# A change to a kernel

A Trainium2 kernel in raw Bass. Each change is traced through the code before it is run; then its result is given, and at the end why.

## The inputs

From the reference program:

~~~python
kernel_name = 'mk_gnn_preln_d2_gnn_r32_d9e01e'
~~~

The reference program's inputs, by name, type and shape:

~~~text
x: float32 [3125, 64]
src: int32 [103125]
dst: int32 [103125]
edge_attr_16: float32 [103125, 16]
edge_type_8: int32 [103125]
edge_weight1: float32 [103125, 1]
L0_gnn_weight: float32 [8, 64, 64]
L0_gnn_h_bias: float32 [64]
L0_gnn_loop_weight: float32 [64, 64]
L1_gnn_weights: float32 [5, 64, 128]
L1_gnn_biases: float32 [5, 64]
L1_gnn_edge_ws: float32 [5, 128, 16]
L1_gnn_edge_bs: float32 [5, 128]
L1_gnn_atts: float32 [5, 2, 128]
~~~

## The kernel

This version passes the check below. Parts that the changes do not touch are left out, as marked.

~~~python
from contextlib import ExitStack, contextmanager
import concourse.bass as bass
from concourse import mybir
ALU = mybir.AluOpType
ACT = mybir.ActivationFunctionType
AX = mybir.AxisListType.X
F32 = mybir.dt.float32
BF16 = mybir.dt.bfloat16
I32 = mybir.dt.int32
U16 = mybir.dt.uint16
P = 128
N, D = 3125, 64
NB = (N + P - 1) // P
NPAD = NB * P
NFULL = N // P
NREST = N - NFULL * P
E = 103125
R = 8
EF = 16
LAYERS, HEADS = 5, 2
NEG_SLOPE = 0.2
LN_EPS = 1e-5
BIG = 1e30
TE, KE = 125, 11
GE = E // (TE * KE)
BUF3 = 3
assert GE * TE * KE == E and GE % BUF3 == 0
G = 8
NG = 104
NT = NG * G
SL = NT * P
GS = G * P
assert NT >= (E + (P - 1) * NB) // P + 1
TURN = 26
NIT = NG // TURN
assert NIT * TURN == NG
NRB = G
TURNS = 4
W_PAY = EF + 4
UNITS = W_PAY // TURNS
ACC = 100
PER_BANK = 5
BANK = 512
NBANK = NB // PER_BANK
EA1 = EF + 1
LOOP = D + HEADS * EA1
XC = HEADS * D + 2 * HEADS
LB = 8
LH = LB // 2
PER_LAYER = 216
FILL_ROWS = SL // P // 16
SB = (NB + 3) // 4
HB = ((NB + 7) // 8, (NB + 3) // 8)
TC = (NT + P - 1) // P
CHUNKS = [(c, min(P, NT - c * P)) for c in range(TC)]
NODE_BATCHES = [(b, min(4, NB - b)) for b in range(0, NB, 4)]
class Order:
    def __init__(self, eng, sem):
        self.eng, self.sem, self.base, self.n = eng, sem, 0, 0
    def step(self, ins):
        self.n += 1
        ins.then_inc(self.sem, 1)
    def settle(self):
        self.eng.wait_ge(self.sem, self.base + self.n)
    def link(self, ins):
        self.step(ins)
        self.settle()
    @contextmanager
    def loop(self, count, per):
        base, n = self.base, self.n
        with self.eng.Fori(0, count) as i:
            self.base, self.n = base + n + i * per, 0
            yield i
            assert self.n == per, (self.n, per)
        self.base, self.n = base, n + count * per
def build_gnn(nc, x, src, dst, edge_attr_16, edge_type_8, edge_weight1, L0_gnn_weight, L0_gnn_h_bias,
              L0_gnn_loop_weight, L1_gnn_weights, L1_gnn_biases, L1_gnn_edge_ws, L1_gnn_edge_bs, L1_gnn_atts, out):
    def dram(name, shape, dt=F32):
        return nc.dram_tensor(name, shape, dt, kind="Internal").ap()
# ... lines 80 to 83 left out
    ce_dram = dram("ce_dram", [LAYERS, P, HEADS * NT])
# ... lines 85 to 89 left out
    with ExitStack() as ctx:
        def sb(name, shape, dt=F32, where=ctx):
            return where.enter_context(nc.sbuf_tensor(name, shape, dt))
        def sem(name):
            return ctx.enter_context(nc.semaphore(name))
        ps = ctx.enter_context(nc.psum_tensor("ps", [P, 8, BANK], F32))
        ident = sb("ident", [P, P])
        iota_row = sb("iota_row", [P, P])
        iota_col = sb("iota_col", [P, 1])
        ones = sb("ones", [P, P])
        zeros = sb("zeros", [P, BANK])
        gate = sb("gate", [P, 1], I32)
        gate2 = sb("gate2", [P, 1])
        gate_act = sb("gate_act", [P, 2])
        x_res = sb("x_res", [P, NB, D])
        h_sb = sb("h_sb", [P, NB, D])
# ... lines 106 to 109 left out
        lone = sb("lone", [P, NB])
        tile0 = sb("tile0", [P, NB])
        mean = sb("mean", [P, NB])
        var = sb("var", [P, NB])
        w_ext = sb("w_ext", [D, LAYERS, XC])
        edge_w = sb("edge_w", [HEADS * EA1, LAYERS, D])
        bias_out = sb("bias_out", [P, LAYERS, D])
        att_bias = sb("att_bias", [P, LAYERS, HEADS])
        with ExitStack() as prep:
            rows16 = sb("rows16", [GE, 2, KE * TE], U16, prep)
# ... lines 120 to 130 left out
            before = sb("before", [P, P], F32, prep)
# ... lines 132 to 155 left out
                same = sb("same", [TE, BUF3, KE, TE], BF16, stage)
        idx_stage = sb("idx_stage", [P, TURN * G], I32)
        ring = sb("ring", [P, TURN * G * P])
        ring0 = ring[:, 0:TURN * G * D].rearrange("p (t c) -> p t c", c=D)
        left_over = ring[:, TURN * G * D:]
        back_size = 2 * P * W_PAY
        back = left_over[0:NG, 0:back_size].rearrange("p (q c) -> p q c", q=2)
# ... lines 163 to 205 left out
        with ExitStack() as zero:
            node_terms = sb("node_terms", [P, NB, 4], F32, zero)
            loop_w = sb("loop_w", [P, NB, HEADS], F32, zero)
            s_src3 = sb("s_src3", [P, 3, HEADS, NB], BF16, zero)
            sj_part = sb("sj_part", [P, HEADS, LH * G], F32, zero)
            slot_vals = sb("slot_vals", [P, HEADS, NT], F32, zero)
            picked_n = sb("picked_n", [P, HEADS * NT], F32, zero)
            with ExitStack() as nodes:
                xt_sb = sb("xt_sb", [P, NB, HEADS * D], F32, nodes)
            filled = sb("filled", [P, GS, 4], F32, zero)
            with ExitStack() as stage:
                s_src = sb("s_src", [P, 2, HEADS, NB], F32, stage)
                hT_l = sb("hT_l", [D, NPAD], F32, stage)
            with ExitStack() as stage:
                lo_hot_n = sb("lo_hot_n", [P, LB, GS], BF16, stage)
                hi_hot_n = sb("hi_hot_n", [P, LB, G * NB], BF16, stage)
# ... lines 222 to 227 left out
                sums_in = sb("sums_in", [P, 2, G, ACC], F32, stage)
            with ExitStack() as stage:
                sums = sb("sums", [P, NB, ACC], F32, stage)
                sumsT = sb("sumsT", [HEADS * EA1, NPAD], F32, stage)
        loop_vals = picked_n[:].rearrange("p (h t) -> p h t", h=HEADS)
        sj_picked = picked_n[:, 0:LH * G * HEADS * NB].rearrange("p (q u h b) -> p q u h b", q=LH, u=G, h=HEADS)
        tmp_nodes = picked_n[:, 0:NB * D].rearrange("p (b d) -> p b d", d=D)
        scores, running, total = scores_all[:], run_total[:, 0], run_total[:, 1]
        consts_ready = sem("consts_ready")
        dve_steps = sem("dve_steps")
        act_steps = sem("act_steps")
        pe_steps = sem("pe_steps")
        pool_steps = sem("pool_steps")
        prep_over = sem("prep_over")
        slots_tiled = sem("slots_tiled")
        edges_in = sem("edges_in")
        x_in = sem("x_in")
        rows_out = sem("rows_out")
# ... lines 246 to 259 left out
        looked_up = sem("looked_up")
        pos_ready = sem("pos_ready")
        back_in = [sem(f"back_in{q}") for q in range(2)]
        back_used = sem("back_used")
        ea_out = [sem(f"ea_out{q}") for q in range(2)]
        staged = sem("staged")
        gathered = [sem(f"gathered{j}") for j in range(TURN)]
        sums_ready = sem("sums_ready")
        sums_used = sem("sums_used")
        hT_turned = sem("hT_turned")
        w0_in = sem("w0_in")
        h_ready = sem("h_ready")
        loop_done = sem("loop_done")
        acc_read = sem("acc_read")
        back_packed = sem("back_packed")
        back_turned = sem("back_turned")
        block_ready = sem("block_ready")
        row_cols_ready = sem("row_cols_ready")
        tiles_ready = sem("tiles_ready")
        tiles_iota = sem("tiles_iota")
        proj_done = sem("proj_done")
        tab0_out = sem("tab0_out")
        tab0_staged = sem("tab0_staged")
        off_ready = sem("off_ready")
        var_ready = sem("var_ready")
        std_ready = sem("std_ready")
        w1_in = sem("w1_in")
# ... lines 287 to 295 left out
        ce_filled = sem("ce_filled")
        ce_out = sem("ce_out")
        ce_in = sem("ce_in")
        xt_back = sem("xt_back")
        hT_ready = [sem(f"hT_ready{q}") for q in range(2)]
# ... lines 301 to 316 left out
        xt_copied = sem("xt_copied")
# ... lines 318 to 333 left out
        wturned = sem("wturned")
        wcopied = sem("wcopied")
        ea_in = [sem(f"ea_in{q}") for q in range(2)]
        sums_copied = sem("sums_copied")
        sums_turned = sem("sums_turned")
        sumsT_ready = sem("sumsT_ready")
        edge_out_done = sem("edge_out_done")
        out_done = sem("out_done")
        init_out = sem("init_out")
        payload_free = sem("payload_free")
        x_done = sem("x_done")
# ... lines 345 to 351 left out
        def by_tile(line):
            whole = (NT // P) * P * P
            return (line[0:whole].rearrange("(c t e) -> t c e", t=P, e=P),
                    line[whole:SL].rearrange("(t e) -> t e", e=P))
        def bank(b, rows, cols, start=0):
            return ps[0:rows, b, start:start + cols]
        def acc_all(c0, c1):
            return ps[:, 0:NBANK, 0:PER_BANK * ACC].rearrange("p k (b c) -> p k b c", c=ACC)[:, :, :, c0:c1]
        @block.gpsimd
        def _(pool):
            order = Order(pool, pool_steps)
            nc.gpsimd.iota(iota_row[:], [[1, P]], base=0, channel_multiplier=0,
                           allow_small_or_imprecise_dtypes=True)
            nc.gpsimd.iota(iota_col[:], [[1, 1]], base=0, channel_multiplier=1,
                           allow_small_or_imprecise_dtypes=True)
            nc.gpsimd.iota(spare_row[:], [[P, NB]], base=SL, channel_multiplier=1,
                           allow_small_or_imprecise_dtypes=True)
            nc.gpsimd.memset(ones[:], 1.0)
            nc.gpsimd.memset(ones16[:], 1.0)
            nc.gpsimd.memset(zeros[:], 0.0)
            nc.gpsimd.memset(zeros16[:], 0.0)
            order.step(nc.gpsimd.memset(gate[:], 0))
            nc.gpsimd.memset(empty_slots[:], 0.0)
            nc.gpsimd.memset(x_res[:, NFULL, :], 0.0).then_inc(consts_ready, 1)
            pool.wait_ge(init_out, 32)
            def arrived(semaphore, value):
                pool.wait_ge(semaphore, value)
                order.settle()
                order.step(nc.gpsimd.tensor_tensor(gate[:], gate[:], gate[:], ALU.add))
            with order.loop(GE // BUF3, BUF3) as i:
                for q in range(BUF3):
                    arrived(pos_ready, i * BUF3 + q + 1)
                    for k in range(KE):
                        pool.indirect_dma_start(
                            slots, bass.IndirectOffsetOnAxis(ap=pos[:, q, k:k + 1], axis=0),
                            payload[:, q, k * W_PAY:(k + 1) * W_PAY], None).then_inc(scat[q], 16)
            pool.wait_ge(prep_over, 1)
            nc.gpsimd.iota(iota_tile[:], [[1, G], [G, NG]], base=0, channel_multiplier=0,
                           allow_small_or_imprecise_dtypes=True).then_inc(tiles_iota, 1)
            def gather(table, ring_rows, it):
                for j in range(TURN):
                    arrived(staged, it * TURN + j + 1)
                    for t in range(j * G, (j + 1) * G):
                        pool.indirect_dma_start(
                            ring_rows[:, t, :], None, table,
                            bass.IndirectOffsetOnAxis(ap=idx_stage[:, t:t + 1], axis=0),
                        ).then_inc(gathered[j], 16)
            pool.wait_ge(tab0_out, 16 * (NB + 1))
            with order.loop(NIT, TURN) as i:
                gather(tab0_rows, ring0, i)
            with order.loop(LAYERS, 2 + NG) as l:
                arrived(fill_ready, l + 1)
                for b in range(NB):
                    pool.indirect_dma_start(
                        fill_dram, bass.IndirectOffsetOnAxis(ap=start_row[:, b:b + 1], axis=0),
                        node_terms[:, b, :], None).then_inc(fill_out, 16)
                arrived(tab1_out, l * 16 + 16)
                with order.loop(NIT, TURN) as i:
                    gather(tab1, ring_rows, (l + 1) * NIT + i)
        @block.sync
        def _(sp):
# ... lines 413 to 454 left out
            sp.wait_ge(w1_zeroed, 1)
            sp.dma_start(w_ext[:, :, 0:HEADS * D], L1_gnn_weights.rearrange("l i o -> i l o")).then_inc(w1_in, 16)
            sp.dma_start(edge_nat[:], L1_gnn_edge_ws.rearrange("l c f -> c l f")).then_inc(w1_in, 16)
            sp.dma_start(bias_out[:], L1_gnn_biases.rearrange("l c -> (l c)").partition_broadcast(P)).then_inc(w1_in, 16)
            with nc.allow_non_contiguous_dma(reason="small weights, turned"):
                sp.dma_start(edge_bias[:], L1_gnn_edge_bs.rearrange("l c -> c l")).then_inc(w1_in, 16)
                for h in range(HEADS):
                    for side in range(2):
                        sp.dma_start(att[h * D:(h + 1) * D, :, side * HEADS + h],
                                     L1_gnn_atts[:, h, side * D:(side + 1) * D].rearrange("l c -> c l")).then_inc(w1_in, 16)
                    for l in range(LAYERS):
                        sp.dma_start(edge_w[h * EA1:h * EA1 + EF, l, :],
                                     L1_gnn_edge_ws[l, h * D:(h + 1) * D, :].rearrange("c f -> f c")).then_inc(w1_in, 16)
                    sp.dma_start(edge_w[h * EA1 + EF:(h + 1) * EA1, :, :],
                                 L1_gnn_edge_bs[:, h * D:(h + 1) * D].unsqueeze(0)).then_inc(w1_in, 16)
            sp.wait_ge(edge_att_ready, 1)
            for k in range(G):
                sp.dma_start(edge_att8[k * EF:(k + 1) * EF, k, :], edge_att[:]).then_inc(edge_att8_in, 16)
            sp.wait_ge(keys_ready, 1)
            whole, left = by_tile(lo_dram)
# ... lines 475 to 479 left out
            def load_features(turns, i, j):
                sp.wait_ge(ea_used, turns * TURN + j + 1)
                sp.dma_start(ea_in_sb[:, j % 2, :],
                             ea_dram[:, bass.ds(i * (TURN * G * EF) + j * G * EF, G * EF)]).then_inc(ea_in[j % 2], 16)
# ... lines 484 to 495 left out
            with sp.Fori(0, LAYERS) as l:
                with sp.Fori(0, NG // LB) as i:
                    for q in range(LB // 2):
                        if q == 0:
                            sp.wait_ge(s_src_ready, l + 1)
                            sp.wait_ge(xt_copied, l * SB + SB)
                        sp.wait_ge(sj_read, l * NG + i * LB + 2 * q + 2)
                        pair = slice(2 * q, 2 * q + 2)
                        sp.dma_start(lo_hot_n[:, pair, :],
# ... lines 505 to 517 left out
        def _(pe):
# ... lines 519 to 575 left out
            def project(b):
                pe.wait_ge(block_ready, b + 1)
                nc.tensor.matmul(bank(7, P, R * D), hT_block[:], w_types[:],
                                 start=True, stop=True).then_inc(proj_done, 1)
# ... lines 580 to 583 left out
            def turn_lines(columns, b0, done):
                for c, rows in CHUNKS:
                    mm = nc.tensor.transpose(bank(b0 + c // 4, rows, P, (c % 4) * P), columns[:, c * P:c * P + rows], ident[:])
                mm.then_inc(done, 1)
            def turn_rows(columns, b0, done):
                for u in range(G):
                    mm = nc.tensor.transpose(bank(b0 + u // 4, NG, P, (u % 4) * P), columns[:, u * NG:(u + 1) * NG], ident[:])
                mm.then_inc(done, 1)
            def arrived(semaphore, value, b):
                pe.wait_ge(semaphore, value)
                nc.tensor.matmul(bank(b, P, 1), zeros[:, 0:P], zeros[:, 0:1], start=True, stop=True)
            columns_of = back.rearrange("g q (e w) -> g q w e", w=W_PAY)
            pe.wait_ge(prep_over, 1)
            with pe.Fori(0, NRB // 2) as i:
# ... lines 598 to 605 left out
            def zero_acc(waits):
                pe.wait_ge(acc_read, waits)
                for k in range(NBANK):
                    mm = nc.tensor.matmul(bank(k, P, PER_BANK * ACC), zeros[:, 0:P], zeros[:, 0:PER_BANK * ACC],
                                          start=True, stop=True)
                mm.then_inc(sums_used, 2)
            def edge_products(i, j):
                q = j % 2
                pe.wait_ge(ea_in[q], i * (8 * TURN) + (j // 2 + 1) * 16)
                nc.tensor.transpose(bank(5, P, P, q * P), ea_in_sb[:, q, :], ident[:]).then_inc(ea_back_turned, 1)
                arrived(ea_turned_ready, i * TURN + j + 1, 6)
                nc.tensor.matmul(bank(6, P, G * LAYERS * HEADS, q * P), ea_turned[:, q, :],
                                 edge_att8[:].rearrange("p k c -> p (k c)"), start=True, stop=True).then_inc(ce_done, 1)
            def add_up(onehot, sums_in, turn, i):
                for j in range(TURN):
                    q = j % 2
                    width = sums_in.shape[3]
                    if width == D:
                        edge_products(i, j)
                    _, offs = nc.values_load_multi_w_load_instructions(
                        tile_off[0:1, bass.ds(i * (TURN * G) + j * G, G)], engines=[mybir.EngineType.PE],
                        min_val=0, max_val=(NBANK - 1) * BANK + (PER_BANK - 1) * ACC)
                    pe.wait_ge(sums_ready, turn * TURN + j + 1)
                    for u in range(G):
                        mm = nc.tensor.matmul(
                            ps[:].rearrange("p k c -> p (k c)")[:, bass.ds(offs[u], width)],
                            onehot[:, q, u, :], sums_in[:, q, u, :],
                            start=False, stop=True, skip_group_check=True)
                    mm.then_inc(sums_used, 1)
# ... lines 635 to 655 left out
            pe.wait_ge(tiles_ready, 1)
            with pe.Fori(0, NIT) as i:
                add_up(onehot0, sums0, i, i)
            with pe.Fori(0, LAYERS) as l:
                arrived(h_ready, l + 2, 5)
                for n, (b0, nb) in enumerate(NODE_BATCHES):
                    if n >= 2:
                        arrived(hT_ready[n % 2], (l + 1) * HB[n % 2] + n // 2, 5 + n % 2)
                    for b in range(b0, b0 + nb):
                        mm = nc.tensor.transpose(bank(5 + n % 2, D, P, (b - b0) * P), h_sb[:, b, :], ident[:])
                    mm.then_inc(hT_turned, 1)
                for q in range(2):
                    arrived(hT_ready[q], (l + 2) * HB[q], 4)
                layer_w = w_ext[:, bass.ds(l, 1), :].rearrange("i o c -> i (o c)")
                for b in range(NB):
                    mm = nc.tensor.matmul(bank(4, P, 2 * HEADS, b * 2 * HEADS), hT_l[:, b * P:(b + 1) * P],
                                          layer_w[:, HEADS * D:XC], start=True, stop=True)
                mm.then_inc(at_done, 1)
                for n, (b0, nb) in enumerate(NODE_BATCHES):
                    if n >= 4:
# ... lines 676 to 690 left out
                                                      s_src3[:, k, :, :].rearrange("p h b -> p (h b)"),
                                                      start=(k == 0), stop=(k == 2))
                        mm.then_inc(sj_done, 1)
                arrived(vals_ready, l + 1, 0)
                for h in range(HEADS):
                    turn_rows(slot_vals[:, h, :], 2 * h, vals_turned)
                for r in range(5):
# ... lines 698 to 717 left out
                                     start=True, stop=True)
                with pe.Fori(0, NIT) as i:
                    add_up(onehot[:], sums_in[:], (l + 1) * NIT + i, i)
                for n in range(NB):
                    if n == 0:
                        arrived(sums_copied, l + 1, 5)
                    if n >= 8 and n % 4 == 0:
                        arrived(sumsT_ready, l * SB + n // 4 - 1, 5 + (n // 4) % 2)
                    mm = nc.tensor.transpose(bank(5 + (n // 4) % 2, HEADS * EA1, P, (n % 4) * P),
                                             sums[:, n, D:LOOP], ident[:])
                    if n % 4 == 3 or n == NB - 1:
                        mm.then_inc(sums_turned, 1)
                arrived(sumsT_ready, (l + 1) * SB, 0)
                for b in range(NB):
                    mm = nc.tensor.matmul(bank(b // 8, P, D, (b % 8) * D), sumsT[:, b * P:(b + 1) * P],
                                          edge_w[:, bass.ds(l, 1), :].rearrange("k o c -> k (o c)"),
                                          start=True, stop=True)
                mm.then_inc(edge_out_done, 1)
        @block.vector
        def _(dve):
            order = Order(dve, dve_steps)
            V = nc.vector
# ... lines 740 to 753 left out
            def layernorm(x_sums, h_out, centred, n):
                order.link(V.tensor_reduce(mean[:], x_sums[:], AX, ALU.add))
                order.link(V.tensor_scalar(mean[:], mean[:], -1.0 / D, None, ALU.mult))
                order.link(V.tensor_tensor(centred, x_sums[:], mean[:].unsqueeze(2).to_broadcast([P, NB, D]), ALU.add))
                order.link(V.tensor_tensor(h_out[:], centred, centred, ALU.mult))
                order.link(V.tensor_reduce(var[:], h_out[:], AX, ALU.add))
                V.tensor_scalar(var[:], var[:], 1.0 / D, LN_EPS, ALU.mult, ALU.add).then_inc(var_ready, 1)
                dve.wait_ge(std_ready, n)
                order.link(V.reciprocal(var[:], var[:]))
                order.link(V.tensor_tensor(centred, centred, var[:].unsqueeze(2).to_broadcast([P, NB, D]), ALU.mult))
                last = V.tensor_scalar(h_out[:], centred, 0.0, None, ALU.max)
                if n == 1:
                    last.then_inc(h_ready, 1)
                else:
                    order.link(last)
# ... lines 769 to 778 left out
            def edge_onehots(g, q):
                V.tensor_tensor(lo_hot[:, q, :, :], iota16[0:TE, :].unsqueeze(1).to_broadcast([TE, KE, P]),
                                edge_parts[:, 0, bass.ds(g, 1), :].rearrange("e o k -> e (o k)")
                                .unsqueeze(2).to_broadcast([TE, KE, P]), ALU.is_equal)
                return V.tensor_tensor(hi_hot[:, q, :, :], iota16[0:TE, 0:NB].unsqueeze(1).to_broadcast([TE, KE, NB]),
                                       edge_parts[:, 1, bass.ds(g, 1), :].rearrange("e o k -> e (o k)")
                                       .unsqueeze(2).to_broadcast([TE, KE, NB]), ALU.is_equal)
# ... lines 786 to 844 left out
            def add_bias(b):
                dve.wait_ge(proj_done, b + 1)
                dve.wait_ge(tab0_out, b * 16 + 16)
                V.tensor_tensor(tab0_sb[:].rearrange("p (r d) -> p r d", d=D),
                                bank(7, P, R * D).rearrange("p (r d) -> p r d", d=D),
                                bias_types[:].unsqueeze(1).to_broadcast([P, R, D]), ALU.add).then_inc(tab0_staged, 1)
# ... lines 851 to 903 left out
            dve.wait_ge(w1_turned, 1)
            V.tensor_copy(w_turned[:].rearrange("p l d -> p (l d)"), bank(5, P, LAYERS * D)).then_inc(w1_copied, 1)
            dve.wait_ge(w1_products, 1)
            V.tensor_copy(w_ext[:, :, HEADS * D:XC], bank(6, D, LAYERS * 2 * HEADS).rearrange("p (l c) -> p l c", l=LAYERS))
            V.tensor_copy(att_bias[:].rearrange("p l h -> p (l h)"), bank(6, P, LAYERS * HEADS, 64))
            V.tensor_copy(edge_att[:], bank(6, EF, LAYERS * HEADS, 32)).then_inc(edge_att_ready, 1)
            order.step(V.memset(keys[:], -1.0))
            order.link(V.tensor_scalar(hi_i[:], idx[:, 0:NT], 7, None, ALU.arith_shift_right))
# ... lines 912 to 969 left out
            order.link(V.tensor_copy(centred.rearrange("p (k b) d -> p k b d", b=PER_BANK), acc_all(0, D)))
            order.link(V.tensor_tensor(x_res[:], x_res[:], centred, ALU.add))
            layernorm(x_res, h_sb, centred, 2)
            dve.wait_ge(ce_out, 16)
            V.memset(gate2[:], 0.0).then_inc(sj_read, LB)
            def carry(columns, n, flags, backward, nothing, r, l):
                V.tensor_copy(carry_col[0:NG, 0:n], columns).then_inc(carry_cols, 1)
                dve.wait_ge(carry_turned, l * 5 + r + 1)
                rows = bank(7, n, NG)
                ops = (ALU.add, ALU.max) if nothing else (ALU.mult, ALU.add)
                if backward:
                    order.step(V.memset(carry_row[0:n, NG - 1:NG], nothing))
                    order.link(V.tensor_tensor_scan(carry_row[0:n, 0:NG - 1][:, ::-1], row_flags[0:n, flags, 1:NG][:, ::-1],
                                                    rows[:, 1:NG][:, ::-1], nothing, *ops))
                else:
                    order.step(V.memset(carry_row[0:n, 0:1], nothing))
                    order.link(V.tensor_tensor_scan(carry_row[0:n, 1:NG], row_flags[0:n, flags, 0:NG - 1],
                                                    rows[:, 0:NG - 1], nothing, *ops))
                V.memset(gate2[:], 0.0).then_inc(carry_rows, 1)
                dve.wait_ge(carry_back, l * 5 + r + 1)
                order.link(V.tensor_copy(carry_in[0:NG, 0:n], bank(7, NG, n, P)))
            def spread_back(values, spread, r, l):
                for h in range(HEADS):
                    order.step(V.tensor_tensor_scan(spread[:, h, ::-1], keep_back_neg[:, ::-1], values[:, h, ::-1], -BIG,
                                                    ALU.add, ALU.max))
                order.settle()
                carry(spread[:, :, 0], HEADS, 2, True, -BIG, r, l)
                for h in range(HEADS):
                    order.step(V.scalar_tensor_tensor(out=spread[:, h, :], in0=tail_neg[:], scalar=carry_in[0:NG, h:h + 1],
                                                      in1=spread[:, h, :], op0=ALU.add, op1=ALU.max))
                order.settle()
            with order.loop(LAYERS, PER_LAYER) as l:
                V.tensor_scalar(h_sb[:], h_sb[:], 0.0, None, ALU.max).then_inc(h_ready, 1)
                for n, (b0, nb) in enumerate(NODE_BATCHES):
                    if n % 2 == 0:
                        dve.wait_ge(hT_turned, (l + 1) * SB + n + 1)
                        V.tensor_copy(hT_l[:, b0 * P:(b0 + nb) * P], bank(5, D, nb * P)).then_inc(hT_ready[0], 1)
                dve.wait_ge(at_done, l + 1)
                at = bank(4, P, NB * 2 * HEADS).rearrange("p (b c) -> p b c", b=NB)
                at_dst, at_src = at[:, :, 0:HEADS], at[:, :, HEADS:]
# ... lines 1010 to 1122 left out
                dve.wait_ge(sums_used, (l + 1) * NG + NG + 2)
                order.link(V.tensor_copy(sums[:].rearrange("p (k b) c -> p k b c", b=PER_BANK), acc_all(0, ACC)))
                dve.wait_ge(xt_back, l * 16 + 16)
                weight_sums = sums[:, :, D:LOOP].rearrange("p b (h f) -> p b h f", h=HEADS)[:, :, :, EF]
                no_edges = lone[:].unsqueeze(2).to_broadcast([P, NB, HEADS])
                V.tensor_tensor(weight_sums, weight_sums, no_edges, ALU.add).then_inc(sums_copied, 1)
                order.link(V.tensor_tensor(loop_w[:], sums[:, :, LOOP:ACC], no_edges, ALU.add))
                for h in range(HEADS):
                    order.link(V.tensor_tensor(tmp_nodes, xt_sb[:, :, h * D:(h + 1) * D],
                                               loop_w[:, :, h:h + 1].to_broadcast([P, NB, D]), ALU.mult))
                    order.link(V.tensor_tensor(sums[:, :, 0:D], sums[:, :, 0:D], tmp_nodes, ALU.add))
                dve.wait_ge(edge_out_done, l + 1)
                order.link(V.tensor_tensor(tmp_nodes, ps[:].rearrange("p k c -> p (k c)")[:, 0:NB * D]
                                           .rearrange("p (b d) -> p b d", d=D), sums[:, :, 0:D], ALU.add))
                order.link(V.scalar_tensor_tensor(out=h_sb[:], in0=tmp_nodes, scalar=1.0 / HEADS,
                                                  in1=bias_out[:, bass.ds(l, 1), :].to_broadcast([P, NB, D]),
                                                  op0=ALU.mult, op1=ALU.add))
            V.tensor_tensor(x_res[:], x_res[:], h_sb[:], ALU.add).then_inc(x_done, 1)
        @block.scalar
        def _(act):
            order = Order(act, act_steps)
# ... lines 1144 to 1146 left out
            def free_payload(i, q):
                act.wait_ge(payload_free, i * BUF3 + q + BUF3)
                act.wait_ge(scat[q], i * (16 * KE) + 16 * KE)
                nc.scalar.copy(gate_act[:, 1:2], gate_act[:, 0:1]).then_inc(payload_free, 1)
            def store_table(b):
                act.wait_ge(tab0_staged, b + 1)
                act.dma_start(tab0_blocks[bass.ds(b, 1)].rearrange("o p c -> (o p) c"), tab0_sb[:]).then_inc(tab0_out, 16)
# ... lines 1154 to 1175 left out
            act.dma_start(ce_dram.rearrange("l p c -> p l c"),
                          ce_sb.rearrange("p (l h) t -> p l (h t)", h=HEADS)).then_inc(ce_out, 16)
            act.wait_ge(var_ready, 2)
            nc.scalar.activation(var[:], var[:], ACT.Sqrt).then_inc(std_ready, 1)
            def arrived(semaphore, value):
                act.wait_ge(semaphore, value)
                order.settle()
                order.step(nc.scalar.copy(gate_act[:, 1:2], gate_act[:, 0:1]))
            with order.loop(LAYERS, 1) as l:
                for n, (b0, nb) in enumerate(NODE_BATCHES):
                    if n % 2 == 1:
                        act.wait_ge(hT_turned, (l + 1) * SB + n + 1)
                        nc.scalar.copy(hT_l[:, b0 * P:(b0 + nb) * P], bank(6, D, nb * P)).then_inc(hT_ready[1], 1)
                act.dma_start(slot_vals[:].rearrange("p h t -> p (h t)"),
                              ce_dram[bass.ds(l, 1)].rearrange("o p c -> (o p) c")).then_inc(ce_in, 16)
                for n, (b0, nb) in enumerate(NODE_BATCHES):
                    act.wait_ge(xt_done, l * SB + n + 1)
                    nc.scalar.copy(xt_sb[:, b0:b0 + nb, :].rearrange("p b c -> p (b c)"),
                                   bank(n % 4, P, nb * HEADS * D)).then_inc(xt_copied, 1)
                act.wait_ge(xt_copied, l * SB + SB)
                act.dma_start(tab1.rearrange("(b p) c -> p b c", p=P), xt_sb[:]).then_inc(tab1_out, 16)
                act.wait_ge(fill_out, l * (16 * NB) + 16 * NB)
                act.wait_ge(tab1_out, l * 16 + 16)
# ... lines 1199 to 1205 left out
                for h in range(HEADS):
                    act.wait_ge(loops_turned, l * HEADS + h + 1)
                    nc.scalar.copy(loop_vals[:, h, :].rearrange("p (k c) -> p k c", k=2),
                                   ps[:, 4 + 2 * h:6 + 2 * h, 0:NT // 2]).then_inc(loops_copied, 1)
                act.dma_start(xt_sb[:], tab1.rearrange("(b p) c -> p b c", p=P)).then_inc(xt_back, 16)
                for n, (b0, nb) in enumerate(NODE_BATCHES):
                    act.wait_ge(sums_turned, l * SB + n + 1)
                    nc.scalar.copy(sumsT[:, b0 * P:(b0 + nb) * P],
                                   bank(5 + n % 2, HEADS * EA1, nb * P)).then_inc(sumsT_ready, 1)
_OUTS = [((N, D), "float32")]
_INS = ["x", "src", "dst", "edge_attr_16", "edge_type_8", "edge_weight1", "L0_gnn_weight", "L0_gnn_h_bias",
        "L0_gnn_loop_weight", "L1_gnn_weights", "L1_gnn_biases", "L1_gnn_edge_ws", "L1_gnn_edge_bs", "L1_gnn_atts"]
def kernel(**inputs):
# ... lines 1219 to 1224 left out
    for name in _INS:
        a = _np.ascontiguousarray(inputs[name])
        arrays[f"in_{name}_dram"] = a
        args.append(nc.dram_tensor(f"in_{name}_dram", a.shape, _mybir.dt.from_np(a.dtype), kind="ExternalInput").ap())
    for i, (shape, dtype) in enumerate(_OUTS):
        dt = _mybir.dt.from_np(_np.dtype(dtype))
        args.append(nc.dram_tensor(f"out_{i}_dram", shape, dt, kind="ExternalOutput").ap())
# ... lines 1232 to 1235 left out
~~~

## The check

Each version is built for the chip and then run in the instruction-level simulator with its race detector on. The run must end, and the outputs must be finite and agree with the reference within bounds. A version can fail by a data race, a semaphore race, a deadlock, NaN or inf, wrong values, a read of memory that it has not written, or a refusal by the build. The simulator fills memory that was never written with NaN and refuses most reads of bytes that still belong to an earlier tile.

## Change 1, to the kernel above

~~~diff
--- before.py
+++ after.py
@@ -47,7 +47,7 @@
 XC = HEADS * D + 2 * HEADS
 LB = 8
 LH = LB // 2
-PER_LAYER = 216
+PER_LAYER = 226
 FILL_ROWS = SL // P // 16
 SB = (NB + 3) // 4
 HB = ((NB + 7) // 8, (NB + 3) // 8)
@@ -98,6 +98,7 @@
         iota_col = sb("iota_col", [P, 1])
         ones = sb("ones", [P, P])
         zeros = sb("zeros", [P, BANK])
+        nothing16 = sb("nothing16", [P, P], BF16)
         gate = sb("gate", [P, 1], I32)
         gate2 = sb("gate2", [P, 1])
         gate_act = sb("gate_act", [P, 2])
@@ -112,8 +113,8 @@
         mean = sb("mean", [P, NB])
         var = sb("var", [P, NB])
         w_ext = sb("w_ext", [D, LAYERS, XC])
-        edge_w = sb("edge_w", [HEADS * EA1, LAYERS, D])
-        bias_out = sb("bias_out", [P, LAYERS, D])
+        w_out = sb("w_out", [LOOP + 1, LAYERS, D])
+        w_out_l = sb("w_out_l", [LOOP + 1, D])
         att_bias = sb("att_bias", [P, LAYERS, HEADS])
         with ExitStack() as prep:
             rows16 = sb("rows16", [GE, 2, KE * TE], U16, prep)
@@ -156,6 +157,8 @@
                 same = sb("same", [TE, BUF3, KE, TE], BF16, stage)
         idx_stage = sb("idx_stage", [P, TURN * G], I32)
         ring = sb("ring", [P, TURN * G * P])
+        hT_l = ring[0:D, 0:NPAD]
+        sumsT = ring[0:LOOP + 1, NPAD:2 * NPAD]
         ring0 = ring[:, 0:TURN * G * D].rearrange("p (t c) -> p t c", c=D)
         left_over = ring[:, TURN * G * D:]
         back_size = 2 * P * W_PAY
@@ -215,7 +218,6 @@
             filled = sb("filled", [P, GS, 4], F32, zero)
             with ExitStack() as stage:
                 s_src = sb("s_src", [P, 2, HEADS, NB], F32, stage)
-                hT_l = sb("hT_l", [D, NPAD], F32, stage)
             with ExitStack() as stage:
                 lo_hot_n = sb("lo_hot_n", [P, LB, GS], BF16, stage)
                 hi_hot_n = sb("hi_hot_n", [P, LB, G * NB], BF16, stage)
@@ -228,10 +230,9 @@
                 sums_in = sb("sums_in", [P, 2, G, ACC], F32, stage)
             with ExitStack() as stage:
                 sums = sb("sums", [P, NB, ACC], F32, stage)
-                sumsT = sb("sumsT", [HEADS * EA1, NPAD], F32, stage)
         loop_vals = picked_n[:].rearrange("p (h t) -> p h t", h=HEADS)
         sj_picked = picked_n[:, 0:LH * G * HEADS * NB].rearrange("p (q u h b) -> p q u h b", q=LH, u=G, h=HEADS)
-        tmp_nodes = picked_n[:, 0:NB * D].rearrange("p (b d) -> p b d", d=D)
+        loop_messages = picked_n[:, 0:2 * 4 * HEADS * D].rearrange("p (q b h d) -> p q b h d", q=2, h=HEADS, d=D)
         scores, running, total = scores_all[:], run_total[:, 0], run_total[:, 1]
         consts_ready = sem("consts_ready")
         dve_steps = sem("dve_steps")
@@ -239,7 +240,6 @@
         pe_steps = sem("pe_steps")
         pool_steps = sem("pool_steps")
         prep_over = sem("prep_over")
-        slots_tiled = sem("slots_tiled")
         edges_in = sem("edges_in")
         x_in = sem("x_in")
         rows_out = sem("rows_out")
@@ -260,7 +260,6 @@
         looked_up = sem("looked_up")
         pos_ready = sem("pos_ready")
         back_in = [sem(f"back_in{q}") for q in range(2)]
-        back_used = sem("back_used")
         ea_out = [sem(f"ea_out{q}") for q in range(2)]
         staged = sem("staged")
         gathered = [sem(f"gathered{j}") for j in range(TURN)]
@@ -274,13 +273,11 @@
         back_packed = sem("back_packed")
         back_turned = sem("back_turned")
         block_ready = sem("block_ready")
-        row_cols_ready = sem("row_cols_ready")
         tiles_ready = sem("tiles_ready")
         tiles_iota = sem("tiles_iota")
         proj_done = sem("proj_done")
         tab0_out = sem("tab0_out")
         tab0_staged = sem("tab0_staged")
-        off_ready = sem("off_ready")
         var_ready = sem("var_ready")
         std_ready = sem("std_ready")
         w1_in = sem("w1_in")
@@ -334,10 +331,12 @@
         wturned = sem("wturned")
         wcopied = sem("wcopied")
         ea_in = [sem(f"ea_in{q}") for q in range(2)]
-        sums_copied = sem("sums_copied")
         sums_turned = sem("sums_turned")
         sumsT_ready = sem("sumsT_ready")
-        edge_out_done = sem("edge_out_done")
+        sums_full = sem("sums_full")
+        hT_done = sem("hT_done")
+        outT_done = sem("outT_done")
+        last_done = sem("last_done")
         out_done = sem("out_done")
         init_out = sem("init_out")
         payload_free = sem("payload_free")
@@ -369,6 +368,7 @@
             nc.gpsimd.memset(ones[:], 1.0)
             nc.gpsimd.memset(ones16[:], 1.0)
             nc.gpsimd.memset(zeros[:], 0.0)
+            nc.gpsimd.memset(nothing16[:], 0.0)
             nc.gpsimd.memset(zeros16[:], 0.0)
             order.step(nc.gpsimd.memset(gate[:], 0))
             nc.gpsimd.memset(empty_slots[:], 0.0)
@@ -455,7 +455,7 @@
             sp.wait_ge(w1_zeroed, 1)
             sp.dma_start(w_ext[:, :, 0:HEADS * D], L1_gnn_weights.rearrange("l i o -> i l o")).then_inc(w1_in, 16)
             sp.dma_start(edge_nat[:], L1_gnn_edge_ws.rearrange("l c f -> c l f")).then_inc(w1_in, 16)
-            sp.dma_start(bias_out[:], L1_gnn_biases.rearrange("l c -> (l c)").partition_broadcast(P)).then_inc(w1_in, 16)
+            sp.dma_start(w_out[LOOP:LOOP + 1, :, :], L1_gnn_biases.unsqueeze(0)).then_inc(w1_in, 16)
             with nc.allow_non_contiguous_dma(reason="small weights, turned"):
                 sp.dma_start(edge_bias[:], L1_gnn_edge_bs.rearrange("l c -> c l")).then_inc(w1_in, 16)
                 for h in range(HEADS):
@@ -463,9 +463,9 @@
                         sp.dma_start(att[h * D:(h + 1) * D, :, side * HEADS + h],
                                      L1_gnn_atts[:, h, side * D:(side + 1) * D].rearrange("l c -> c l")).then_inc(w1_in, 16)
                     for l in range(LAYERS):
-                        sp.dma_start(edge_w[h * EA1:h * EA1 + EF, l, :],
+                        sp.dma_start(w_out[D + h * EA1:D + h * EA1 + EF, l, :],
                                      L1_gnn_edge_ws[l, h * D:(h + 1) * D, :].rearrange("c f -> f c")).then_inc(w1_in, 16)
-                    sp.dma_start(edge_w[h * EA1 + EF:(h + 1) * EA1, :, :],
+                    sp.dma_start(w_out[D + h * EA1 + EF:D + (h + 1) * EA1, :, :],
                                  L1_gnn_edge_bs[:, h * D:(h + 1) * D].unsqueeze(0)).then_inc(w1_in, 16)
             sp.wait_ge(edge_att_ready, 1)
             for k in range(G):
@@ -498,7 +498,6 @@
                     for q in range(LB // 2):
                         if q == 0:
                             sp.wait_ge(s_src_ready, l + 1)
-                            sp.wait_ge(xt_copied, l * SB + SB)
                         sp.wait_ge(sj_read, l * NG + i * LB + 2 * q + 2)
                         pair = slice(2 * q, 2 * q + 2)
                         sp.dma_start(lo_hot_n[:, pair, :],
@@ -591,7 +590,7 @@
                 mm.then_inc(done, 1)
             def arrived(semaphore, value, b):
                 pe.wait_ge(semaphore, value)
-                nc.tensor.matmul(bank(b, P, 1), zeros[:, 0:P], zeros[:, 0:1], start=True, stop=True)
+                nc.tensor.matmul(bank(b, P, 1, BANK - 1), nothing16[:], nothing16[:, 0:1], start=True, stop=True)
             columns_of = back.rearrange("g q (e w) -> g q w e", w=W_PAY)
             pe.wait_ge(prep_over, 1)
             with pe.Fori(0, NRB // 2) as i:
@@ -656,20 +655,21 @@
             pe.wait_ge(tiles_ready, 1)
             with pe.Fori(0, NIT) as i:
                 add_up(onehot0, sums0, i, i)
+            pe.wait_ge(h_ready, 2)
+            for n, (b0, nb) in enumerate(NODE_BATCHES):
+                if n >= 2:
+                    pe.wait_ge(hT_done, n - 1)
+                for b in range(b0, b0 + nb):
+                    mm = nc.tensor.transpose(bank(5 + n % 2, D, P, (b - b0) * P), h_sb[:, b, :], ident[:])
+                mm.then_inc(hT_turned, 1)
+            pe.wait_ge(hT_done, 2)
             with pe.Fori(0, LAYERS) as l:
-                arrived(h_ready, l + 2, 5)
+                layer_w = w_ext[:, bass.ds(l, 1), :].rearrange("i o c -> i (o c)")
                 for n, (b0, nb) in enumerate(NODE_BATCHES):
-                    if n >= 2:
-                        arrived(hT_ready[n % 2], (l + 1) * HB[n % 2] + n // 2, 5 + n % 2)
+                    arrived(hT_done, l * SB + n + 1, 4)
                     for b in range(b0, b0 + nb):
-                        mm = nc.tensor.transpose(bank(5 + n % 2, D, P, (b - b0) * P), h_sb[:, b, :], ident[:])
-                    mm.then_inc(hT_turned, 1)
-                for q in range(2):
-                    arrived(hT_ready[q], (l + 2) * HB[q], 4)
-                layer_w = w_ext[:, bass.ds(l, 1), :].rearrange("i o c -> i (o c)")
-                for b in range(NB):
-                    mm = nc.tensor.matmul(bank(4, P, 2 * HEADS, b * 2 * HEADS), hT_l[:, b * P:(b + 1) * P],
-                                          layer_w[:, HEADS * D:XC], start=True, stop=True)
+                        mm = nc.tensor.matmul(bank(4, P, 2 * HEADS, b * 2 * HEADS), hT_l[:, b * P:(b + 1) * P],
+                                              layer_w[:, HEADS * D:XC], start=True, stop=True)
                 mm.then_inc(at_done, 1)
                 for n, (b0, nb) in enumerate(NODE_BATCHES):
                     if n >= 4:
@@ -691,6 +691,7 @@
                                                       s_src3[:, k, :, :].rearrange("p h b -> p (h b)"),
                                                       start=(k == 0), stop=(k == 2))
                         mm.then_inc(sj_done, 1)
+                pe.wait_ge(xt_copied, l * SB + SB)
                 arrived(vals_ready, l + 1, 0)
                 for h in range(HEADS):
                     turn_rows(slot_vals[:, h, :], 2 * h, vals_turned)
@@ -718,21 +719,28 @@
                                      start=True, stop=True)
                 with pe.Fori(0, NIT) as i:
                     add_up(onehot[:], sums_in[:], (l + 1) * NIT + i, i)
-                for n in range(NB):
-                    if n == 0:
-                        arrived(sums_copied, l + 1, 5)
-                    if n >= 8 and n % 4 == 0:
-                        arrived(sumsT_ready, l * SB + n // 4 - 1, 5 + (n // 4) % 2)
-                    mm = nc.tensor.transpose(bank(5 + (n // 4) % 2, HEADS * EA1, P, (n % 4) * P),
-                                             sums[:, n, D:LOOP], ident[:])
-                    if n % 4 == 3 or n == NB - 1:
+                for n in range(SB + 1):
+                    if n < SB:
+                        b0, nb = NODE_BATCHES[n]
+                        if n >= 2:
+                            pe.wait_ge(sumsT_ready, l * SB + n - 1)
+                        arrived(sums_full, l * SB + n + 1, 5 + n % 2)
+                        for b in range(b0, b0 + nb):
+                            mm = nc.tensor.transpose(bank(5 + n % 2, LOOP + 1, P, (b - b0) * P),
+                                                     sums[:, b, 0:LOOP + 1], ident[:])
                         mm.then_inc(sums_turned, 1)
-                arrived(sumsT_ready, (l + 1) * SB, 0)
-                for b in range(NB):
-                    mm = nc.tensor.matmul(bank(b // 8, P, D, (b % 8) * D), sumsT[:, b * P:(b + 1) * P],
-                                          edge_w[:, bass.ds(l, 1), :].rearrange("k o c -> k (o c)"),
-                                          start=True, stop=True)
-                mm.then_inc(edge_out_done, 1)
+                    if n > 0:
+                        b0, nb = NODE_BATCHES[n - 1]
+                        if n > 4:
+                            pe.wait_ge(hT_done, (l + 1) * SB + n - 4)
+                        arrived(sumsT_ready, l * SB + n, (n - 1) % 4)
+                        nc.tensor.matmul(bank((n - 1) % 4, D, nb * P), w_out_l[:], sumsT[:, b0 * P:(b0 + nb) * P],
+                                         start=True, stop=True).then_inc(outT_done, 1)
+            pe.wait_ge(hT_done, (LAYERS + 1) * SB)
+            for b in range(NB):
+                mm = nc.tensor.matmul(bank(b // 8, P, D, (b % 8) * D), sumsT[:, b * P:(b + 1) * P],
+                                      w_out[:, LAYERS - 1, :], start=True, stop=True)
+            mm.then_inc(last_done, 1)
         @block.vector
         def _(dve):
             order = Order(dve, dve_steps)
@@ -905,6 +913,9 @@
             V.tensor_copy(w_turned[:].rearrange("p l d -> p (l d)"), bank(5, P, LAYERS * D)).then_inc(w1_copied, 1)
             dve.wait_ge(w1_products, 1)
             V.tensor_copy(w_ext[:, :, HEADS * D:XC], bank(6, D, LAYERS * 2 * HEADS).rearrange("p (l c) -> p l c", l=LAYERS))
+            V.tensor_scalar(w_out[0:D, :, :], ident[0:D, 0:D].unsqueeze(1).to_broadcast([D, LAYERS, D]),
+                            1.0 / HEADS, None, ALU.mult)
+            V.tensor_scalar(w_out[D:LOOP, :, :], w_out[D:LOOP, :, :], 1.0 / HEADS, None, ALU.mult)
             V.tensor_copy(att_bias[:].rearrange("p l h -> p (l h)"), bank(6, P, LAYERS * HEADS, 64))
             V.tensor_copy(edge_att[:], bank(6, EF, LAYERS * HEADS, 32)).then_inc(edge_att_ready, 1)
             order.step(V.memset(keys[:], -1.0))
@@ -970,6 +981,10 @@
             order.link(V.tensor_copy(centred.rearrange("p (k b) d -> p k b d", b=PER_BANK), acc_all(0, D)))
             order.link(V.tensor_tensor(x_res[:], x_res[:], centred, ALU.add))
             layernorm(x_res, h_sb, centred, 2)
+            V.memset(gate2[:], 0.0).then_inc(h_ready, 1)
+            for n, (b0, nb) in enumerate(NODE_BATCHES):
+                dve.wait_ge(hT_turned, SB + n + 1)
+                V.tensor_copy(hT_l[:, b0 * P:(b0 + nb) * P], bank(5 + n % 2, D, nb * P)).then_inc(hT_done, 1)
             dve.wait_ge(ce_out, 16)
             V.memset(gate2[:], 0.0).then_inc(sj_read, LB)
             def carry(columns, n, flags, backward, nothing, r, l):
@@ -999,11 +1014,6 @@
                                                       in1=spread[:, h, :], op0=ALU.add, op1=ALU.max))
                 order.settle()
             with order.loop(LAYERS, PER_LAYER) as l:
-                V.tensor_scalar(h_sb[:], h_sb[:], 0.0, None, ALU.max).then_inc(h_ready, 1)
-                for n, (b0, nb) in enumerate(NODE_BATCHES):
-                    if n % 2 == 0:
-                        dve.wait_ge(hT_turned, (l + 1) * SB + n + 1)
-                        V.tensor_copy(hT_l[:, b0 * P:(b0 + nb) * P], bank(5, D, nb * P)).then_inc(hT_ready[0], 1)
                 dve.wait_ge(at_done, l + 1)
                 at = bank(4, P, NB * 2 * HEADS).rearrange("p (b c) -> p b c", b=NB)
                 at_dst, at_src = at[:, :, 0:HEADS], at[:, :, HEADS:]
@@ -1123,21 +1133,26 @@
                 dve.wait_ge(sums_used, (l + 1) * NG + NG + 2)
                 order.link(V.tensor_copy(sums[:].rearrange("p (k b) c -> p k b c", b=PER_BANK), acc_all(0, ACC)))
                 dve.wait_ge(xt_back, l * 16 + 16)
+                no_edges = lone[:].unsqueeze(2).to_broadcast([P, NB, HEADS])
+                order.step(V.tensor_tensor(loop_w[:], sums[:, :, LOOP:ACC], no_edges, ALU.add))
                 weight_sums = sums[:, :, D:LOOP].rearrange("p b (h f) -> p b h f", h=HEADS)[:, :, :, EF]
-                no_edges = lone[:].unsqueeze(2).to_broadcast([P, NB, HEADS])
-                V.tensor_tensor(weight_sums, weight_sums, no_edges, ALU.add).then_inc(sums_copied, 1)
-                order.link(V.tensor_tensor(loop_w[:], sums[:, :, LOOP:ACC], no_edges, ALU.add))
-                for h in range(HEADS):
-                    order.link(V.tensor_tensor(tmp_nodes, xt_sb[:, :, h * D:(h + 1) * D],
-                                               loop_w[:, :, h:h + 1].to_broadcast([P, NB, D]), ALU.mult))
-                    order.link(V.tensor_tensor(sums[:, :, 0:D], sums[:, :, 0:D], tmp_nodes, ALU.add))
-                dve.wait_ge(edge_out_done, l + 1)
-                order.link(V.tensor_tensor(tmp_nodes, ps[:].rearrange("p k c -> p (k c)")[:, 0:NB * D]
-                                           .rearrange("p (b d) -> p b d", d=D), sums[:, :, 0:D], ALU.add))
-                order.link(V.scalar_tensor_tensor(out=h_sb[:], in0=tmp_nodes, scalar=1.0 / HEADS,
-                                                  in1=bias_out[:, bass.ds(l, 1), :].to_broadcast([P, NB, D]),
-                                                  op0=ALU.mult, op1=ALU.add))
-            V.tensor_tensor(x_res[:], x_res[:], h_sb[:], ALU.add).then_inc(x_done, 1)
+                order.link(V.tensor_tensor(weight_sums, weight_sums, no_edges, ALU.add))
+                order.link(V.memset(sums[:, :, LOOP:LOOP + 1], 1.0))
+                for n, (b0, nb) in enumerate(NODE_BATCHES):
+                    blocks = slice(b0, b0 + nb)
+                    message = loop_messages[:, n % 2, 0:nb]
+                    order.link(V.tensor_tensor(message, xt_sb[:, blocks, :].rearrange("p b (h d) -> p b h d", h=HEADS),
+                                               loop_w[:, blocks, :].unsqueeze(3).to_broadcast([P, nb, HEADS, D]), ALU.mult))
+                    order.link(V.tensor_tensor(sums[:, blocks, 0:D], sums[:, blocks, 0:D], message[:, :, 0, :], ALU.add))
+                    V.tensor_tensor(sums[:, blocks, 0:D], sums[:, blocks, 0:D], message[:, :, 1, :],
+                                    ALU.add).then_inc(sums_full, 1)
+                for n, (b0, nb) in enumerate(NODE_BATCHES):
+                    dve.wait_ge(outT_done, l * SB + n + 1)
+                    V.tensor_scalar(hT_l[:, b0 * P:(b0 + nb) * P], bank(n % 4, D, nb * P), 0.0, None,
+                                    ALU.max).then_inc(hT_done, 1)
+            dve.wait_ge(last_done, 1)
+            V.tensor_tensor(x_res[:].rearrange("p b d -> p (b d)"), x_res[:].rearrange("p b d -> p (b d)"),
+                            ps[:].rearrange("p k c -> p (k c)")[:, 0:NB * D], ALU.add).then_inc(x_done, 1)
         @block.scalar
         def _(act):
             order = Order(act, act_steps)
@@ -1177,21 +1192,20 @@
                           ce_sb.rearrange("p (l h) t -> p l (h t)", h=HEADS)).then_inc(ce_out, 16)
             act.wait_ge(var_ready, 2)
             nc.scalar.activation(var[:], var[:], ACT.Sqrt).then_inc(std_ready, 1)
+            act.wait_ge(ce_out, 16)
             def arrived(semaphore, value):
                 act.wait_ge(semaphore, value)
                 order.settle()
                 order.step(nc.scalar.copy(gate_act[:, 1:2], gate_act[:, 0:1]))
             with order.loop(LAYERS, 1) as l:
                 for n, (b0, nb) in enumerate(NODE_BATCHES):
-                    if n % 2 == 1:
-                        act.wait_ge(hT_turned, (l + 1) * SB + n + 1)
-                        nc.scalar.copy(hT_l[:, b0 * P:(b0 + nb) * P], bank(6, D, nb * P)).then_inc(hT_ready[1], 1)
-                act.dma_start(slot_vals[:].rearrange("p h t -> p (h t)"),
-                              ce_dram[bass.ds(l, 1)].rearrange("o p c -> (o p) c")).then_inc(ce_in, 16)
-                for n, (b0, nb) in enumerate(NODE_BATCHES):
                     act.wait_ge(xt_done, l * SB + n + 1)
                     nc.scalar.copy(xt_sb[:, b0:b0 + nb, :].rearrange("p b c -> p (b c)"),
                                    bank(n % 4, P, nb * HEADS * D)).then_inc(xt_copied, 1)
+                    if n == 0:
+                        act.dma_start(slot_vals[:].rearrange("p h t -> p (h t)"),
+                                      ce_dram[bass.ds(l, 1)].rearrange("o p c -> (o p) c")).then_inc(ce_in, 16)
+                nc.scalar.copy(w_out_l[:], w_out[:, bass.ds(l, 1), :].rearrange("k o c -> k (o c)"))
                 act.wait_ge(xt_copied, l * SB + SB)
                 act.dma_start(tab1.rearrange("(b p) c -> p b c", p=P), xt_sb[:]).then_inc(tab1_out, 16)
                 act.wait_ge(fill_out, l * (16 * NB) + 16 * NB)
@@ -1211,7 +1225,7 @@
                 for n, (b0, nb) in enumerate(NODE_BATCHES):
                     act.wait_ge(sums_turned, l * SB + n + 1)
                     nc.scalar.copy(sumsT[:, b0 * P:(b0 + nb) * P],
-                                   bank(5 + n % 2, HEADS * EA1, nb * P)).then_inc(sumsT_ready, 1)
+                                   bank(5 + n % 2, LOOP + 1, nb * P)).then_inc(sumsT_ready, 1)
 _OUTS = [((N, D), "float32")]
 _INS = ["x", "src", "dst", "edge_attr_16", "edge_type_8", "edge_weight1", "L0_gnn_weight", "L0_gnn_h_bias",
         "L0_gnn_loop_weight", "L1_gnn_weights", "L1_gnn_biases", "L1_gnn_edge_ws", "L1_gnn_edge_bs", "L1_gnn_atts"]
~~~

### Trace

1. The diff in order.
 - `PER_LAYER` goes from 216 to 226.
 - `nothing16` (bf16 [128,128]), `w_out` [99,5,64] and `w_out_l` [99,64] are new. `edge_w` and `bias_out` go.
 - `hT_l` and `sumsT` become views of `ring`, columns 0:3200 and 3200:6400. `loop_messages` replaces `tmp_nodes` on `picked_n`.
 - Semaphores `sums_full`, `hT_done`, `outT_done` and `last_done` come in. `slots_tiled`, `back_used`, `row_cols_ready`, `off_ready`, `sums_copied` and `edge_out_done` go.
 - Pool gains one memset. In sync, weight loads go into `w_out` and the `xt_copied` wait goes.
 - PE: the dummy matmul of `arrived` moves to column 511; a prologue of transposes is added; the at products start per batch; an `xt_copied` wait precedes `vals_ready`; the tail pipelines transposes with `w_out_l` products; a final product follows the loop.
 - DVE: `w_out` is scaled, there is a prologue of `hT_l` copies, and the layer tail and final sum are new.
 - ACT: a `ce_out` wait is added, `hT_l` copies go, the `slot_vals` load moves, `w_out_l` is copied and `sumsT` widens to 99 rows.

2. Count check. NB=25, SB=7, LOOP=64+34=98, ACC=100. The old tail counted 1 (sums) + 1 (loop_w) + 4 (heads) + 2 = 8. The new tail counts sums, loop_w, weight_sums and memset = 4, plus 2 × 7 = 14, giving 18. The uncounted instructions carry other semaphores. 216 − 8 + 18 = 226, so the assertion in `Order.loop` holds.

3. Space. `nothing16` adds 256 B and `w_out_l` 256 B. `w_out` equals `edge_w` in bytes per partition, and `bias_out` frees 1280 B. Two 12800 B stage buffers go. The `ring` has 26624 columns and the views end at 6400. No growth.

4. Algebra. `w_out` rows 0:64 are identity/2, rows 64:98 are edge weights and biases /2, and row 98 is the layer bias unscaled. `sums` column 98 becomes 1.0. The product is (node sum + edge part)/2 + bias, as before. The ReLU moved from the layer top to the `hT_l` write. Layer 0 takes the `layernorm` output, already clipped at 0. The last layer is read through `sumsT` without ReLU, as the old `h_sb` was.

5. Is `sums[:, :, 98]` overwritten before `loop_w` reads it? The `loop_w` add is a counted `step`; the `weight_sums` link settles both; only then does `memset(sums[:, :, LOOP:LOOP + 1], 1.0)` run. Closed.

6. Operands. DVE writes `w_out[0:D]` from partition 0 and `w_out[D:LOOP]` from partition 64, 34 rows. Partition 98 is written only by a DMA. The transpose gives [99,128] and four fill 512 columns. The product has K=99, M=64, N=512: one bank. `message` is [128,4,2,64], with 3 free dimensions. For n=6, nb=1 and the slices shrink alike.

7. Who fills `w_out` before the in-place scaling? The bias load replaces a load one for one, so the `w1_in` total is unchanged. The place where that total is awaited is left out; the scaling follows `w1_products`, which depends on loads of the same semaphore. ACT reads `w_out` after `var_ready` 2, a later DVE increment. `w_out_l` is rewritten after every `xt_done` of its layer, behind PE's previous `outT` products, and its first read follows `sumsT_ready`, incremented by later ACT copies on a strict FIFO engine.

8. `hT_done` values. The prologue adds 7. Prologue transpose n=2 reuses bank 5 and waits 1; n=6 waits 5, the copy of n=4. Layer 0 waits 1..7. Layer 0's tail brings the count to 14 and layer 1 waits 8..14. Layer 4 waits 29..35, and the final wait is 42 = 6 × 7. `hT_turned` starts at 7 from the earlier phase: the old loop waited `(l + 1) * SB + n + 1`, and the prologue waits 8..14. Consistent.

9. Tail of layer 0. DVE increments `sums_full` seven times without waiting on PE. PE n=0 transposes into bank 5, n=1 into bank 6; n=2 first waits `sumsT_ready` 1. Product index 0 goes to bank 0 after `sumsT_ready` 1. At n=5 index 4 reuses bank 0 and waits `hT_done` 7+1, the DVE read of index 0. At n=7 it waits 10, the read of index 2 in bank 2. DVE starts those reads after issuing all batches. No cycle. Each dummy write at column 511 comes after the same bank waits, so no reader shares its bank.

10. DVE WAR. `message` slot 0 is rewritten at n=2 after the unlinked third add of n=0, with two links of n=1 between; the later links complete behind it on a FIFO engine. Closed.

11. `ring` aliasing. DVE writes `hT_l` after `outT_done`, and ACT writes `sumsT` after `sums_full`; both follow DVE's wait on all `sums_used`, so the rows have been consumed. The next gather starts after `tab1_out`, which follows all `xt_copied`, which follow PE's last read of `hT_l`, itself behind the `sumsT` products on PE. In the prologue, could `ce_sb`, still read by the `ce_out` DMA, lie under columns 0:3200? Its declaration is left out, but it was filled from the products of `edge_products` while `ring0` (columns 0:13312) received gathers, so it cannot lie there. `centred` is last read before the linked end of `layernorm`.

12. ACT. The old `hT_turned` wait carried `ce_out` through DVE. The new `act.wait_ge(ce_out, 16)` replaces it before `slot_vals` and `xt_sb` are written. DVE's reads of the previous layer's `xt_sb` precede `hT_done`, then `xt_done`. Closed.

13. The removed `xt_copied` wait in sync. Its first use was `lo_hot_n` over the old `hT_l`; that alias is gone, and `s_src` is covered by `s_src_ready`. `xt_sb` shares bytes with `filled`, below the stages. A second use: it kept the sj products behind ACT's reads of banks 0 to 3. The sj matmul's bank is partly left out. If it lies in banks 0 to 3, a collision follows; the Trainium skill's page on PSUM says TensorE writes against ScalarE reads in one bank and quadrant are an error. The new wait stands before `arrived(vals_ready, l + 1, 0)`, the first printed use of bank 0, which fits sj using banks 4 to 7 with `LH` = 4. Not settled by printed lines.

14. Final product. After `hT_done` 42 all readers of banks 0 to 3 are done; 25 blocks of 64 columns fill 1600 contiguous columns; `last_done` 1 gates the add into `x_res`.

15. Weighing. Counts, values, aliases and bank reuse all close on printed lines. The riskiest new access is `hT_l` in `ring`, closed by the `tab1_out` chain before `gather`. What stays open is the sj bank against ACT's copies, and hidden uses of removed names. The forecast is a pass, with a PSUM data race as the main alternative.

Verdict before the run: it passes the check (chance of passing: 76 in 100).

### Result

The version passed the check.

## Why change 1 passed

A near version failed with a data race:

~~~text
RaceCondition: Single-core race (core 0)
READ(ce_dram) without proper synchronization with prior op WRITE(ce_dram) that updates ce_out to 16, but this READ only waited on ce_out >= 0. Both are SDMA packets (numbered per (queue, engine) ring, over the whole run, in the order their producers registered them): prior is packets on HWDGE queue of Activation (qActDynamicHW) engines 0,1,2,3,4,5,6,7,8,9,10,11,12,13,14,15 (#241 on engine 0); current is packets on HWDGE queue of Activation (qActDynamicHW) engines 0,1,2,3,4,5,6,7,8,9,10,11,12,13,14,15 (#242 on engine 0): same ring (engine 0), but no packet from #241 up to (not including) #242 c [cut]
[cut]
~~~

From that version to this one (the hunks that bear on the fault; 10 others are left out):

~~~diff
--- before.py
+++ after.py
@@ -1195,4 +1193,5 @@
             act.wait_ge(var_ready, 2)
             nc.scalar.activation(var[:], var[:], ACT.Sqrt).then_inc(std_ready, 1)
+            act.wait_ge(ce_out, 16)
             def arrived(semaphore, value):
                 act.wait_ge(semaphore, value)
~~~

The weak place is ACT's reload of `slot_vals` from `ce_dram`, just after ACT itself issues the DMA that writes `ce_dram` with `.then_inc(ce_out, 16)`.

Before the change, ACT first waited on `hT_turned`. PE's transposes needed `h_ready`, which DVE raised at the layer top only after `dve.wait_ge(ce_out, 16)`. The change deletes those ACT waits and puts the first transposes and `hT_done` copies ahead of DVE's `ce_out` wait. ACT's new predecessor, `xt_done`, can therefore be met in layer 0 without `ce_out`. The added `act.wait_ge(ce_out, 16)` before the loop closes this; later layers need no more, since `ce_dram` is written once.

The near version lacks this line in the printed hunk; the 10 other hunks are left out. Its message names a READ(ce_dram) that "only waited on ce_out >= 0" against the WRITE that takes `ce_out` to 16, both on the Activation queue. The deciding rule is in the Trainium skill's DMA page: a DMA that reads what an earlier DMA writes is not ordered behind it by sharing its queue, and the read must come after a wait for the full completion count. The message agrees, refusing the shared ring as an order.

The near run stopped at that race, so it says nothing about what the left-out hunks change after it.

On a chip. No chip run of this version is shown, and a pass in the simulator leaves that open.

The trace in hindsight. The forecast was right. Step 12 decided it: the old `hT_turned` wait carried `ce_out` through DVE, and the new ACT wait replaces it. Recounted: 216 − 8 + 18 = 226; `hT_done` ends at 6 × 7 = 42; the views end at column 6400 of 26624. Step 7 (the `w1_in` total), step 11 (where `ce_sb` lies) and step 13 (the sj bank) rested on left-out lines. The pass settles these doubts for the simulator only. Step 15 ranked `hT_l` in `ring` as the riskiest access, though the near run failed at the `ce_dram` reload that step 12 had closed.

To carry over. When a change deletes a wait or moves a stage ahead of one, list the DMA completions that reached other engines only through it. Sharing a queue does not order a DRAM reload behind its store; a wait for the store's full count, made directly or carried through another engine, does.
